# A change to a kernel

A Trainium2 kernel in raw Bass. Each change is traced through the code before it is run; then its result is given, and at the end why.

## The inputs

The reference program's inputs, by name, type and shape:

~~~text
x: float32 [8, 512, 256]
ctx_768: float32 [8, 1024, 192]
L0_xattn_w_q: float32 [256, 1024]
L0_xattn_w_kv: float32 [192, 2048]
L0_xattn_w_out: float32 [1024, 256]
L0_xattn_b_out: float32 [256]
L0_ffn_Wr: float32 [256, 8]
L0_ffn_br: float32 [8]
L0_ffn_W1: float32 [8, 256, 256]
L0_ffn_b1: float32 [8, 256]
L0_ffn_W2: float32 [8, 256, 256]
L0_ffn_b2: float32 [8, 256]
L1_xattn_q_w: float32 [256, 256]
L1_xattn_q_b: float32 [256]
L1_xattn_k_w: float32 [256, 192]
L1_xattn_k_b: float32 [256]
L1_xattn_v_w: float32 [256, 192]
L1_xattn_v_b: float32 [256]
L1_xattn_o_w: float32 [256, 256]
L1_xattn_o_b: float32 [256]
L1_ffn_W_in: float32 [256, 1024]
L1_ffn_b_in: float32 [1024]
L1_ffn_W_out: float32 [1024, 256]
L1_ffn_b_out: float32 [256]
~~~

## The kernel

This version passes the check below. Parts that the changes do not touch are left out, as marked.

~~~python
from contextlib import ExitStack
import concourse.bass as bass
from concourse import mybir
F32 = mybir.dt.float32
F32R = mybir.dt.float32r
I32 = mybir.dt.int32
U32 = mybir.dt.uint32
ALU = mybir.AluOpType
ACT = mybir.ActivationFunctionType
AX = mybir.AxisListType
P = 128
B, NQ, D = 8, 512, 256
# ... lines 13 to 19 left out
NP = H0 // 2
# ... lines 21 to 28 left out
JQ = D // HD1
# ... lines 30 to 42 left out
def pair(b, p):
    return Pair(b, p, p // 2, p % 2)
def pair_in_loop(b, h, u):
    return Pair(b, 2 * h + 1 + u, h + (u + 1) // 2, (1 + u) % 2)
def row_statistics(nc, dve, xb, stats, mv, veps, s_ln, before):
    for qt in range(QT):
        nc.vector.bn_stats(stats[:, qt, :], xb[qt]).then_inc(s_ln, 1)
    dve.wait_ge(s_ln, before + 4)
# ... lines 51 to 53 left out
    dve.wait_ge(s_ln, before + 9)
# ... lines 55 to 63 left out
def first_attention(nc, ident, ones, mhalf, d, wk_parts, ctx_parts, x_next):
    with ExitStack() as ctx:
# ... lines 66 to 69 left out
        def sem(name):
            return ctx.enter_context(nc.semaphore("a0_" + name))
# ... lines 72 to 92 left out
        q_hl = sb("q_hl", [P, 2, 2, NQ], F32R)
        q_hm = sb("q_hm", [P, 2, 2, NQ], F32R)
        prob = sb("prob", [P, RING, 2, NQ])
        prob_sum = sb("prob_sum", [P, 2, NQ])
        o_raw = sb("o_raw", [P, NQ])
        recip = sb("recip", [P, NQ])
        oT = sb("oT", [P, NP, NQ])
        kh_n = sb("kh_n", [P, NK], F32R)
        kl_n = sb("kl_n", [P, NK], F32R)
        ql_n = sb("ql_n", [P, NQ], F32R)
        qz = sb("qz", [P, 2, NQ], F32R)
        mhalves = sb("mhalves", [P, QT, 2, 2])
        mcol = sb("mcol", [P, 2, QT, 2])
        ps_t = [psum(f"t{i}", [P, 2, NQ]) for i in range(2)]
        ps_m = psum("m", [P, 2, 512])
        ps_o = psum("o", [P, NQ])
        ps_x = psum("x", [P, NQ])
        out_banks = [ps_o[:], ps_x[:], ps_m[:, 0, :], ps_m[:, 1, :]]
        s_first = sem("ident_and_first_x")
        s_raw = sem("raw_weights")
        s_wh = sem("weights_high")
        s_wl = sem("weights_low")
        s_ws = sem("wk_parts_stored")
        s_ch = sem("ctx_high")
        s_cl = sem("ctx_low")
        s_cs = sem("ctx_parts_stored")
        s_xin = sem("x_in")
        s_xres = sem("x_res")
        s_xs = sem("x_stored")
        s_const = sem("const")
        s_ctx = sem("ctx_loaded")
        s_w = [sem("w_loaded0"), sem("w_loaded1")]
        s_vp = [sem("v_pair0"), sem("v_pair1")]
        s_ln = sem("ln_steps")
        s_rstd = sem("rstd")
        s_bias = sem("bias_added")
        s_tr = sem("transposed")
        s_xnT = sem("xnT_ready")
        s_vps = sem("v_projected")
        s_va = sem("v_kept_by_act")
        s_vd = sem("v_kept_by_dve")
        s_kq = sem("kq_projected")
        s_hi = sem("kq_split_hi")
        s_lo = sem("kq_split_lo")
        s_stk = sem("kq_stacked")
        s_zero = sem("zero_fills")
        s_mx = sem("max_scores")
        s_max = sem("max_taken")
        s_mcol = sem("max_of_halves")
        s_mrow = sem("max_rows")
        s_mkept = sem("max_rows_kept")
        s_qk = sem("scores")
        s_exp = sem("exp_done")
        s_pv = sem("pv_done")
        s_acc = sem("sums_added")
# ... lines 148 to 153 stand in the diff
        s_x = sem("x_updated")
        ctx_weights = ((ctx_high[:], 0, P), (ctx_low[:], 0, P), (ctx_high[:], 1, P),
                       (ctx_tail[:], 2, P), (ctx_tail[:], 3, P))
        ZEROS = 3
        STACKS = 16 * 12
        raw_v = oT[:, 0:4, :].rearrange("p (c a) n -> p c (a n)", c=2)
        raw_k = oT[:, 4:8, :].rearrange("p (c a) n -> p c (a n)", c=2)
        pieces_k = k_hh[:].rearrange("p u h k -> p (u h) k")
        def split_tasks():
            for raw, out in ((raw_v, wv), (raw_k, pieces_k)):
                yield raw[:, 0, :], out[:, 0, :], None, out[:, 1, :]
                yield raw[0:DC1, 1, :], out[0:DC1, 2, :], out[DC1:P, 2, :], out[0:DC1, 3, :]
        block = ctx.enter_context(nc.Block())
        @block.sync
        def _(sp):
            x_view = d["x"].rearrange("(t p) f -> p t f", p=P)
            x_out = x_next.rearrange("(t p) f -> p t f", p=P)
            sp.dma_start(x_res[:], x_view[:, 0:QT, :]).then_inc(s_first, 16)
            sp.dma_start(ident[:], d["ident"]).then_inc(s_first, 16)
            def load_w(pr, col):
                u = pr.set
                sp.dma_start(wq[:, u], d["wq"][bass.ds(col, 1)].rearrange("a (c k) n -> k (a c) n", k=P)
                             ).then_inc(s_w[u], 16)
                sp.dma_start(wk[:, u, :, :].bitcast(F32),
                             wk_parts[bass.ds(col, 1), :, :, :].rearrange("a p c n -> p (a c) n")
                             ).then_inc(s_w[u], 16)
            def load_weights(nx):
                sp.wait_ge(s_kq, 3 * nx.g - 3)
                load_w(nx, nx.p)
            def load_values(nx):
                sp.wait_ge(s_pv, KT * nx.g)
                sp.dma_start(v_pair[:, nx.set], v_all[:, :, bass.ds(nx.p * P, P)]).then_inc(s_vp[nx.set], 16)
            def stack(nx):
                u = nx.set
                heads = (slice(0, HD0), slice(HD0, P))
                def move(dst, src):
                    sp.dma_start(dst.bitcast(F32), src.bitcast(F32)).then_inc(s_stk, 16)
                sp.wait_ge(s_hi, 3 * nx.g + 1)
                for hd in range(2):
                    move(k_hh[heads[0], u, hd, :], kh_n[heads[hd], :])
                    move(k_hh[heads[1], u, hd, :], kh_n[heads[hd], :])
                sp.wait_ge(s_hi, 3 * nx.g + 3)
                for hd in range(2):
                    move(q_hl[heads[0], u, hd, :], qz[heads[hd], hd, :])
                    move(q_hm[heads[0], u, hd, :], qz[heads[hd], hd, :])
                sp.wait_ge(s_lo, 3 * nx.g + 1)
                for hd in range(2):
                    move(k_lm[heads[0], u, hd, :], kl_n[heads[hd], :])
                sp.wait_ge(s_lo, 3 * nx.g + 3)
                for hd in range(2):
                    move(q_hl[heads[1], u, hd, :], ql_n[heads[hd], :])
            def load_context(b):
                sp.dma_start(ctx_raw[:, 0, :], d["ctxT"][bass.ds(b, 1), 0:P, :].rearrange("a k n -> k (a n)")
                             ).then_inc(s_ctx, 16)
                sp.dma_start(ctx_raw[0:DC1, 1, :],
# ... lines 209 to 213 left out
            def batch(b, first, last):
                if not last:
# ... lines 216 to 224 left out
                load_weights(pair(b, 1))
                load_values(pair(b, 1))
# ... lines 227 to 230 left out
                if not last:
                    sp.wait_ge(s_ln, 14 * (b + 2))
                    load_context(b + 1)
                load_weights(pair(b, 2))
                stack(pair(b, 1))
                load_values(pair(b, 2))
                with sp.Fori(0, NP // 2 - 2) as h:
                    for v in range(2):
                        load_weights(pair_in_loop(b, h, v + 2))
                        stack(pair_in_loop(b, h, v + 1))
                        load_values(pair_in_loop(b, h, v + 2))
                load_weights(pair(b, NP - 1))
                stack(pair(b, NP - 2))
                load_values(pair(b, NP - 1))
                if not last:
                    sp.wait_ge(s_kq, 3 * (NP * (b + 1) - 1))
                    load_w(pair(b + 1, 0), 0)
                stack(pair(b, NP - 1))
                if not last:
                    stack(pair(b + 1, 0))
            load_context(0)
            sp.dma_start(raw_v[:, 0, :], d["wv"][0:P, :]).then_inc(s_raw, 16)
            sp.dma_start(raw_v[0:DC1, 1, :], d["wv"][P:DC, :]).then_inc(s_raw, 16)
            sp.dma_start(raw_k[:, 0, :].rearrange("p (a n) -> p a n", a=NP),
                         d["wk"][:, 0:P, :].rearrange("a k n -> k a n")).then_inc(s_raw, 16)
            sp.dma_start(raw_k[0:DC1, 1, :].rearrange("p (a n) -> p a n", a=NP),
                         d["wk"][:, P:DC, :].rearrange("a k n -> k a n")).then_inc(s_raw, 16)
            sp.dma_start(bout[:], d["bout"]).then_inc(s_const, 16)
            sp.dma_start(wout[:], d["wout"].rearrange("(h p) f -> p h f", p=P)).then_inc(s_const, 16)
            sp.wait_ge(s_wh, 6)
            sp.wait_ge(s_wl, 4)
            sp.wait_ge(s_zero, ZEROS)
            for c in range(4):
                sp.dma_start(wk_parts[:, :, c, :].rearrange("a p n -> p a n"),
                             pieces_k[:, c, :].bitcast(F32).rearrange("p (a n) -> p a n", a=NP)
                             ).then_inc(s_ws, 16)
            sp.wait_ge(s_ws, 64)
            load_w(pair(0, 0), 0)
            stack(pair(0, 0))
            batch(0, True, False)
            with sp.Fori(1, B - 1) as b:
                batch(b, False, False)
            batch(B - 1, False, True)
            store(B - 1)
            sp.wait_ge(s_xs, 16 * B)
            sp.wait_ge(s_cs, 48 * B)
        @block.tensor
        def _(pe):
            def turn_queries(b):
                pe.wait_ge(s_ln, 14 * (b + 1))
                for c in range(DCH):
                    for qt in range(QT):
                        mm = pe.transpose(ps_m[:, c, qt * P:(qt + 1) * P], xn[:, qt, c * P:(c + 1) * P],
                                          ident[:])
                mm.then_inc(s_tr, 1)
            def project_k(pr):
                pe.wait_ge(s_w[pr.set], 32 * pr.loads)
                u = pr.set
                for n in range(2):
                    keys = slice(n * 512, (n + 1) * 512)
                    for context, piece, rows in ctx_weights:
                        mm = pe.matmul(ps_m[:, n, :], wk[0:rows, u, piece, :], context[:, keys],
                                       start=(piece == 0 and context is ctx_weights[0][0]), stop=(piece == 3))
                    mm.then_inc(s_kq, 1)
# ... lines 295 to 301 stand in the diff
                hd, qt, n = c // (MS // 2), c // 2 % QT, c % 2
                if c == 0:
                    pe.wait_ge(s_lo, 3 * pr.g + 1)
                    pe.wait_ge(s_hi, 3 * pr.g + 3)
                elif c >= 2:
                    pe.wait_ge(s_max, MS * pr.g + c - 1)
                pe.matmul(ps_m[:, n, :], qz[:, hd, qt * P:(qt + 1) * P],
                          kh_n[:, n * 512:(n + 1) * 512], start=True, stop=True).then_inc(s_mx, 1)
            def max_rows(pr):
                pe.wait_ge(s_mcol, pr.g + 1)
                pe.wait_ge(s_lo, 3 * pr.g + 3)
                for qt in range(QT):
                    mm = pe.matmul(ps_x[HD0:HD0 + 2, qt * P:(qt + 1) * P], mcol[:, pr.set, qt, :],
                                   ident[:], start=True, stop=True)
                mm.then_inc(s_mrow, 1)
            def scores(pr, t, among=None):
                u = pr.set
                keys = slice(t * P, (t + 1) * P)
                if t == 0:
                    pe.wait_ge(s_stk, STACKS * (pr.g + 1))
                if t >= 2:
                    pe.wait_ge(s_exp, KT * pr.g + t - 1)
                for hd in range(2):
                    pe.matmul(ps_t[t % 2][:, hd, :], k_hh[:, u, hd, keys], q_hl[:, u, hd, :],
                              start=True, stop=False)
                if among is not None:
                    max_scores(*among)
                for hd in range(2):
                    if t == 0:
                        pe.wait_ge(s_mkept, 2 * pr.g + 1 + hd)
                    mm = pe.matmul(ps_t[t % 2][:, hd, :], k_lm[0:HD0 + 2, u, hd, keys],
                                   q_hm[0:HD0 + 2, u, hd, :], start=False, stop=True)
                mm.then_inc(s_qk, 1)
            def probs_v(pr, t):
                pe.wait_ge(s_exp, KT * pr.g + t + 1)
                for hd in range(2):
                    mm = pe.matmul(ps_o[hd * HD0:(hd + 1) * HD0, :],
                                   v_pair[:, pr.set, t, hd * HD0:(hd + 1) * HD0], prob[:, t % RING, hd, :],
                                   start=(t == 0), stop=(t == KT - 1))
                mm.then_inc(s_pv, 1)
            def denominators(pr):
                pe.wait_ge(s_acc, (KT - 1) * (pr.g + 2))
                for hd in range(2):
                    mm = pe.matmul(ps_x[hd * HD0:(hd + 1) * HD0, :], ones[:, 0:HD0],
                                   prob_sum[:, hd, :], start=True, stop=True)
                mm.then_inc(s_den, 1)
            def attend(pr, before, nx, turned=None):
                todo = [(nx, c) for c in range(MS)] if nx is not None else []
                def maxima(count):
                    for _ in range(min(count, len(todo))):
                        max_scores(*todo.pop(0))
                def among():
                    return todo.pop(0) if todo else None
                scores(pr, 0)
# ... lines 356 to 386 stand in the diff
                probs_v(pr, KT - 2)
                probs_v(pr, KT - 1)
            def project_v(b, t):
                if t >= 2:
                    pe.wait_ge(s_va if t % 2 == 0 else s_vd, KT // 2 * b + t // 2)
                for n in range(2):
                    cols = slice(n * 512, (n + 1) * 512)
                    for context, piece, rows in ctx_weights:
                        mm = pe.matmul(ps_t[t % 2][:, n, :], context[:, t * P:(t + 1) * P], wv[0:rows, piece, cols],
                                       start=(piece == 0 and context is ctx_weights[0][0]), stop=(piece == 3))
                mm.then_inc(s_vps, 1)
            def project_out(b):
                pe.wait_ge(s_ot, NP * (b + 1))
                for qt in range(QT):
                    for hp in range(NP):
                        mm = pe.matmul(out_banks[qt][:, 0:D], oT[:, hp, qt * P:(qt + 1) * P],
                                       wout[:, hp, :], start=(hp == 0), stop=(hp == NP - 1))
                    mm.then_inc(s_out, 1)
                pe.wait_ge(s_x, QT * (b + 1))
            def batch(b, last):
                pe.wait_ge(s_va, KT // 2 * (b + 1))
                pe.wait_ge(s_vd, KT // 2 * (b + 1))
                attend(pair(b, 0), None, pair(b, 1))
                with pe.Fori(0, NP // 2 - 1) as h:
                    for u in range(2):
# ... lines 412 to 418 stand in the diff
                    for t in range(KT):
                        if t == 2:
                            pe.wait_ge(s_mkept, 2 * NP * (b + 1) + 2)
                            denominators(pair(b, NP - 1))
                        project_v(b + 1, t)
                project_out(b)
            pe.sem_inc(s_pv, KT)
            pe.sem_inc(s_den, 2)
            pe.wait_ge(s_first, 32)
            turn_queries(0)
            pe.wait_ge(s_xnT, 1)
            pe.wait_ge(s_cl, 2)
            pe.wait_ge(s_wl, 2)
            first = pair(0, 0)
            for t in range(KT):
                project_v(0, t)
                if t == KT // 2 - 1:
                    project_k(first)
                    project_q(first, None)
                for c in FIRST_MAXIMA.get(t, []):
                    max_scores(first, c)
            max_rows(first)
            pe.wait_ge(s_const, 32)
            pe.wait_ge(s_sel, 4)
            with pe.Fori(0, B - 1) as b:
                batch(b, False)
            batch(B - 1, True)
        @block.scalar
        def _(act):
            def exps(pr, t):
                act.wait_ge(s_qk, KT * pr.g + t + 1)
                act.wait_ge(s_pv, KT * (pr.g + 1) + t - RING + 1)
                act.wait_ge(s_acc, (KT - 1) * (pr.g + 1) + (max(t - RING, 1) if t >= RING else t - RING + 1))
                nc.scalar.activation(prob[:, t % RING], ps_t[t % 2][:, :, :], ACT.Exp,
                                     scale=SCALE0).then_inc(s_exp, 1)
            def split_high_k(nx):
                act.wait_ge(s_kq, 3 * nx.g + 2)
                nc.scalar.copy(kh_n[:], ps_m[:].rearrange("p a n -> p (a n)")).then_inc(s_hi, 1)
            def split_high_q(nx):
                act.wait_ge(s_kq, 3 * nx.g + 3)
                for hd in range(2):
                    rows = slice(hd * HD0, (hd + 1) * HD0)
                    nc.scalar.copy(qz[rows, hd, :], ps_x[rows, :]).then_inc(s_hi, 1)
            def keep_max_rows(nx):
                act.wait_ge(s_mrow, nx.g + 1)
                for hd in range(2):
                    nc.scalar.copy(q_hm[HD0:HD0 + 2, nx.set, hd, :], ps_x[HD0:HD0 + 2, :]).then_inc(s_mkept, 1)
            def keep_o(pr):
# ... lines 467 to 472 stand in the diff
                    out, whole = ctx_high[:], ctx_raw[:, 0, :]
# ... lines 474 to 480 stand in the diff
                        if t == 2:
# ... lines 482 to 494 stand in the diff
                keep_o(pr)
            def keep_turned(b):
                act.wait_ge(s_tr, b + 1)
                nc.scalar.copy(xnT[:], ps_m[:]).then_inc(s_xnT, 1)
            def keep_v(b, t):
# ... lines 500 to 519 stand in the diff
                    nc.scalar.mul(k_lm[HD0:HD0 + 2, u, hd, :],
                                  ident[HD0:HD0 + 2, HD0 + hd:HD0 + hd + 1].to_broadcast([2, NK]), -1.0
                                  ).then_inc(s_sel, 1)
            for c in range(2):
                split_context_high(0, c)
            act.wait_ge(s_raw, 64)
            for whole, high, second, _low in split_tasks():
                nc.scalar.copy(high, whole).then_inc(s_wh, 1)
                if second is not None:
                    nc.scalar.copy(second, whole).then_inc(s_wh, 1)
            keep_turned(0)
            keep_v(0, 0)
            keep_v(0, 2)
            act.wait_ge(s_ws, 64)
            first = pair(0, 0)
            act.wait_ge(s_zero, ZEROS)
            split_high_k(first)
            split_high_q(first)
            keep_v(0, 4)
            keep_v(0, 6)
            keep_max_rows(first)
            with act.Fori(0, B - 1) as b:
                batch(b, False)
            batch(B - 1, True)
        @block.vector
        def _(dve):
            rows = [x_in[:, qt, :] for qt in range(QT)]
            first_rows = [x_res[:, qt, :] for qt in range(QT)]
            def split_context_low(b, c):
                dve.wait_ge(s_ch, 2 * b + c + 1)
                if c == 0:
                    low, whole, high = ctx_low[:], ctx_raw[:, 0, :], ctx_high[:]
                else:
                    low, whole, high = ctx_tail[DC1:P, :], ctx_raw[0:DC1, 1, :], ctx_tail[0:DC1, :]
                nc.vector.tensor_tensor(low, whole, high, ALU.subtract).then_inc(s_cl, 1)
            def split_low(nx):
                dve.wait_ge(s_hi, 3 * nx.g + 1)
                nc.vector.tensor_tensor(kl_n[:], ps_m[:].rearrange("p a n -> p (a n)"), kh_n[:],
                                        ALU.subtract).then_inc(s_lo, 1)
                for hd in range(2):
                    dve.wait_ge(s_hi, 3 * nx.g + 2 + hd)
                    rows = slice(hd * HD0, (hd + 1) * HD0)
                    nc.vector.tensor_tensor(ql_n[rows, :], ps_x[rows, :], qz[rows, hd, :],
                                            ALU.subtract).then_inc(s_lo, 1)
            def take_max(nx, c):
                dve.wait_ge(s_mx, MS * nx.g + c + 1)
                hd, qt, n = c // (MS // 2), c // 2 % QT, c % 2
                nc.vector.tensor_reduce(mhalves[:, qt, hd, n:n + 1], ps_m[:, n, :],
                                        AX.X, ALU.max).then_inc(s_max, 1)
            def join_max(nx):
# ... lines 570 to 578 stand in the diff
                nc.vector.tensor_tensor(oT[:, pr.p, :] if isinstance(pr.p, int) else
                                        oT[:, bass.ds(pr.p, 1), :].rearrange("p a n -> p (a n)"),
                                        o_raw[:], recip[:], ALU.mult).then_inc(s_ot, 1)
            def attend(before, nx, split=None):
                if before is not None:
                    invert(before)
                    normalise(before)
                if nx is not None:
                    split_low(nx)
                    for c in range(MS):
                        if split is not None and c == MS // 2:
                            split_context_low(split, 0)
                        take_max(nx, c)
                    join_max(nx)
                    if split is not None:
                        split_context_low(split, 1)
            def keep_v(b, t):
                dve.wait_ge(s_vps, KT * b + t + 1)
                nc.vector.tensor_copy(v_all[:, t, :], ps_t[1][:].rearrange("p a n -> p (a n)")
                                      ).then_inc(s_vd, 1)
            def batch(b, last):
                if not last:
                    dve.wait_ge(s_tr, b + 1)
                    dve.wait_ge(s_xin, 16 * (b + 1))
                    normalise_rows(nc, dve, rows, stats, mv, veps, rstd, xn, s_ln, s_rstd,
                                   b + 1, b + 2)
                attend(None, pair(b, 1))
                with dve.Fori(0, NP // 2 - 2) as h:
                    attend(pair_in_loop(b, h, -1), pair_in_loop(b, h, 1))
                    attend(pair_in_loop(b, h, 0), pair_in_loop(b, h, 2))
                attend(pair(b, NP - 4), pair(b, NP - 2))
                attend(pair(b, NP - 3), pair(b, NP - 1), split=None if last else b + 1)
                attend(pair(b, NP - 2), None if last else pair(b + 1, 0))
                if not last:
                    dve.wait_ge(s_vp[0], 16 * (NP // 2) * (b + 1))
                    dve.wait_ge(s_vp[1], 16 * (NP // 2) * (b + 1))
                    keep_v(b + 1, 1)
                invert(pair(b, NP - 1))
                normalise(pair(b, NP - 1))
                if not last:
                    for t in range(3, KT, 2):
                        keep_v(b + 1, t)
                dve.wait_ge(s_bias, b + 1)
                for qt in range(QT):
                    dve.wait_ge(s_out, QT * b + qt + 1)
                    nc.vector.tensor_tensor(x_res[:, qt, :], out_banks[qt][:, 0:D], x_res[:, qt, :], ALU.add
                                            ).then_inc(s_x, 1)
            dve.wait_ge(s_first, 32)
            normalise_rows(nc, dve, first_rows, stats, mv, veps, rstd, xn, s_ln, s_rstd, 0, 1)
            for c in range(2):
                split_context_low(0, c)
            for n, (whole, high, _second, low) in enumerate(split_tasks()):
                dve.wait_ge(s_wh, n // 2 * 3 + n % 2 + 1)
                nc.vector.tensor_tensor(low, whole, high, ALU.subtract).then_inc(s_wl, 1)
            first = pair(0, 0)
# ... lines 634 to 645 left out
        def _(pool):
# ... lines 647 to 657 left out
            def add_probs(g):
                acc = prob_sum[:]
                for t in range(1, KT):
                    pool.wait_ge(s_exp, KT * g + t + 1)
                    if t == 1:
                        pool.wait_ge(s_den, g + 2)
# ... lines 664 to 667 left out
            def batch(b, last):
                if not last:
# ... lines 670 to 681 left out
def experts(nc, x_sb, ident, mhalf, d, x_before):
    with ExitStack() as ctx:
# ... lines 684 to 687 left out
        def sem(name):
            return ctx.enter_context(nc.semaphore("e_" + name))
# ... lines 690 to 765 left out
        def _(pe):
# ... lines 767 to 782 left out
            def two_batches(i, last):
                for u in range(2):
# ... lines 785 to 796 left out
                    if not (last and u):
# ... lines 798 to 812 left out
        def _(act):
            def keep_turned(b):
                act.wait_ge(s_tr, b + 1)
                nc.scalar.copy(xnT[:, :, bass.ds(b * NQ, NQ)], ps_tr[:]).then_inc(s_xnT, 1)
            def two_batches(i, last):
                for u in range(2):
# ... lines 819 to 826 left out
                    if not (last and u):
# ... lines 828 to 872 left out
        def _(pool):
# ... lines 874 to 878 left out
            def two_batches(i, last):
                for u in range(2):
                    b = 2 * i + u
                    if not (last and u):
# ... lines 883 to 898 left out
def second_attention(nc, x_sb, ident, mhalf, d, ctx_parts, x_dram, spare, s_win, s_xs):
    with ExitStack() as ctx:
# ... lines 901 to 904 left out
        def sem(name):
            return ctx.enter_context(nc.semaphore("a1_" + name))
# ... lines 907 to 934 left out
        recip = sb("recip", [P, JQ])
# ... lines 936 to 942 left out
        ps_x = psum("x", [P, NQ])
        out_banks = [ps_o[:], ps_x[:], ps_m[:, 0, :], ps_m[:, 1, :]]
# ... lines 945 to 968 left out
        s_qk = sem("scores")
# ... lines 970 to 972 left out
        s_rec = sem("recip_done")
        s_on = sem("o_normalised")
        s_otr = sem("o_transposed")
        s_ot = sem("oT_ready")
# ... lines 977 to 1057 left out
        def _(pe):
            def turn_queries(b, c):
                pe.wait_ge(s_ln, 14 * (b + 1))
                for qt in range(QT):
                    mm = pe.transpose(ps_x[:, qt * P:(qt + 1) * P], xn[:, qt, c * P:(c + 1) * P], ident[:])
                mm.then_inc(s_tr, 1)
            def project(G, n, c, between=None):
                if c > 0:
                    pe.wait_ge(s_lo, 3 * G + c)
                if c < 2:
                    keys = slice(c * 512, (c + 1) * 512)
                    for step, (context, piece, rows) in enumerate(ctx_weights):
                        mm = pe.matmul(ps_x[:], wvp[0:rows, piece, n, :], context[:, keys],
# ... lines 1071 to 1074 left out
                else:
                    pe.matmul(ps_x[:], wqp[:, 0, n, :], xnT[:, 0, :], start=True, stop=False)
                    if between:
                        between(1)
                    pe.matmul(ps_x[:], wqp[:, 1, n, :], xnT[:, 1, :], start=False, stop=True).then_inc(s_kq, 1)
# ... lines 1080 to 1088 left out
            def max_rows(G, u):
                pe.wait_ge(s_mc, G + 1)
                for qt in range(QT):
                    mm = pe.matmul(ps_x[3 * QD:3 * QD + GH, qt * P:(qt + 1) * P], mcol[:, u, qt, :], ident[:],
                                   start=True, stop=True)
                mm.then_inc(s_mrow, 1)
            def scores(G, u, t, j):
                keys = slice(t * P, (t + 1) * P)
                if t > 0:
                    pe.wait_ge(s_exp, 2 * KT * G + 2 * t + j - 1)
                else:
                    pe.wait_ge(s_mkept, 2 * G + 1 + j)
                for h in range(2):
                    mm = pe.matmul(ps_t[j][:, h, :], vs[:, u, 2 * j + h, keys], qs[:, u, 2 * j + h, :],
                                   start=True, stop=True)
                mm.then_inc(s_qk, 1)
            def probs_v(G, n, t):
                pe.wait_ge(s_exp, 2 * KT * G + 2 * t + 2)
                for h in range(GH):
                    mm = pe.matmul(ps_o[QD * h:QD * (h + 1), :], v_all[:, t, GH * n + h, :],
                                   prob[:, t % RB, h, :], start=(t == 0), stop=(t == KT - 1))
                mm.then_inc(s_pv, 1)
            def attend(b, n, left):
                G, u = NG * b + n, n % 2
                todo = list(range(CMB)) if n < NG - 1 or left else []
                def maxima(count):
                    for _ in range(min(count, len(todo))):
                        max_scores(G + 1, (n + 1) % 2, todo.pop(0))
                ahead = n < NG - 2 or left
                maxima(2)
                pe.wait_ge(s_st[u], STACK * (2 * b + n // 2 + 1))
                for t in range(KT):
                    odd = t in (1, 3, 5)
                    if odd:
                        maxima(1)
                    scores(G, u, t, 0)
                    maxima(1)
                    scores(G, u, t, 1)
                    if t < KT - 1:
                        maxima(1)
                    if t == 1:
                        pe.wait_ge(s_oraw, G)
                    if t >= 1:
                        probs_v(G, n, t - 1)
                        if t < KT - 1:
                            maxima(1)
                    if ahead and n == 2 and t in (0, 2):
                        if t == 2:
                            pe.wait_ge(s_lo, 3 * (G + 2) + 1)
                        turn_queries(b + 1, t // 2)
                    if odd:
                        if ahead:
                            if n == 2 and t < 5:
                                pe.wait_ge(s_xnT, DCH * (b + 1) + t // 2 + 1)
                                pe.wait_ge(s_ctx, 48 * (b + 2))
                            project(G + 2, (n + 2) % NG, t // 2, maxima)
                        else:
                            maxima(1)
                        maxima(1)
                assert not todo
                if n < NG - 1 or left:
                    if ahead:
                        pe.wait_ge(s_lo, 3 * (G + 3))
                    max_rows(G + 1, (n + 1) % 2)
                probs_v(G, n, KT - 1)
# ... lines 1154 to 1167 left out
            def batch(b, left):
                pe.wait_ge(s_vk, KT * (b + 1))
                for n in range(NG):
                    attend(b, n, left)
# ... lines 1172 to 1179 left out
                pe.wait_ge(s_ot, b + 1)
# ... lines 1181 to 1213 left out
        def _(act):
# ... lines 1215 to 1219 left out
            def split_high(G, n, c):
# ... lines 1221 to 1223 left out
                nc.scalar.activation(out, ps_x[:], ACT.Identity,
                                     bias=(bvp if c < 2 else bqp)[:, n:n + 1]).then_inc(s_hi, 1)
            def keep_turned(b, c):
                act.wait_ge(s_tr, DCH * b + c + 1)
                nc.scalar.copy(xnT[:, c, :].rearrange("p (j r) -> p r j", j=JQ),
                               ps_x[:].rearrange("p (r j) -> p r j", j=JQ)).then_inc(s_xnT, 1)
            def keep_max_rows(G, u):
                act.wait_ge(s_mrow, G + 1)
                for j in range(2):
                    nc.scalar.copy(qs[3 * QD:3 * QD + GH, u, 2 * j:2 * j + 2, :],
                                   ps_x[3 * QD:3 * QD + GH, :].unsqueeze(1).to_broadcast([GH, 2, NQ])
                                   ).then_inc(s_mkept, 1)
            def attend(b, n, left):
                G, u = NG * b + n, n % 2
                ahead = n < NG - 2 or left
                if ahead:
                    act.wait_ge(s_st[u], STACK * (2 * b + n // 2 + 1))
                for t in range(KT):
                    exps(G, t, 0)
                    exps(G, t, 1)
                    if ahead and n == 2 and t in (0, 2):
                        keep_turned(b + 1, t // 2)
                    if ahead and t in (1, 3, 5):
                        split_high(G + 2, (n + 2) % NG, t // 2)
                if n < NG - 1 or left:
                    keep_max_rows(G + 1, (n + 1) % 2)
            def batch(b, left):
                for n in range(NG):
                    attend(b, n, left)
                act.wait_ge(s_otr, b + 1)
                nc.scalar.copy(oT[:], ps_m[:]).then_inc(s_ot, 1)
            act.wait_ge(s_raw, 64)
            for whole, high, second, _low in split_tasks():
                nc.scalar.copy(high, whole).then_inc(s_wh, 1)
                if second is not None:
                    nc.scalar.copy(second, whole).then_inc(s_wh, 1)
# ... lines 1260 to 1277 left out
        def _(dve):
            def rows_of(b):
                return [x_sb[:, bass.ds(b * QT + qt, 1), :].rearrange("p a f -> p (a f)") for qt in range(QT)]
            def split_low(G, n, c):
# ... lines 1282 to 1285 left out
                nc.vector.scalar_tensor_tensor(low, ps_x[:], (bvp if c < 2 else bqp)[:, n:n + 1], high,
# ... lines 1287 to 1300 left out
            def divide(G, n):
                dve.wait_ge(s_oraw, G + 1)
                nc.vector.reciprocal(recip[:], o_rows[:, :, HD1]).then_inc(s_rec, 1)
                dve.wait_ge(s_rec, G + 1)
                nc.vector.tensor_tensor(o_n[:, n, :].rearrange("p (j f) -> p j f", j=JQ), o_rows[:, :, 0:HD1],
                                        recip[:].unsqueeze(2).to_broadcast([P, JQ, HD1]), ALU.mult
                                        ).then_inc(s_on, 1)
            def attend(b, n, left):
                G, u = NG * b + n, n % 2
                ahead = n < NG - 2 or left
                if n < NG - 1 or left:
                    for c in range(CMB):
                        if c == 2 and n > 0:
                            keep_o(G - 1)
                        if c == 5 and n > 0:
                            divide(G - 1, n - 1)
                        if ahead and c in LOWS:
                            if c == LOWS[0]:
                                dve.wait_ge(s_st[u], STACK * (2 * b + n // 2 + 1))
                            split_low(G + 2, (n + 2) % NG, LOWS.index(c))
                        take_max(G + 1, (n + 1) % 2, c)
                    combine(G + 1, (n + 1) % 2)
                elif n > 0:
                    keep_o(G - 1)
                    divide(G - 1, n - 1)
# ... lines 1326 to 1332 left out
            def batch(b, left):
                for n in range(NG):
                    attend(b, n, left)
# ... lines 1336 to 1388 left out
def round_clipped(nc, dve, out, in_, scale, least, most, sem, before):
    nc.vector.tensor_scalar(out, in_, scale, least, ALU.mult, ALU.max).then_inc(sem, 1)
    dve.wait_ge(sem, before + 1)
    nc.vector.tensor_scalar(out, out, most, MAGIC, ALU.min, ALU.add).then_inc(sem, 1)
    dve.wait_ge(sem, before + 2)
    nc.vector.tensor_scalar(out, out, MAGIC, None, ALU.subtract).then_inc(sem, 1)
def quantised_layer(nc, ident, ones, mhalf, d, x_dram, out, spare, s_win, s_xs):
    x_view = x_dram.rearrange("(t p) f -> p t f", p=P)
    out_view = out.rearrange("(t p) f -> p t f", p=P)
    with ExitStack() as ctx:
        def sb(name, shape, dt=F32, to=ctx):
            return to.enter_context(nc.sbuf_tensor("f_" + name, shape, dt))
        def quantise_weights(dve, w, whole, top, s, inv, loaded, need, s_wq):
# ... lines 1402 to 1407 left out
            nc.vector.reciprocal(s[:], top[:]).then_inc(s_wq, 1)
# ... lines 1409 to 1411 left out
            nc.vector.reciprocal(inv[:], s[:]).then_inc(s_wq, 1)
# ... lines 1413 to 1423 left out
        def sem(name):
            return ctx.enter_context(nc.semaphore("f_" + name))
# ... lines 1426 to 1441 left out
        def whole_amax(block, key, cols, steps, turned):
            part, row, low, every, scale, inv = amax[key]
            @block.tensor
            def _(pe):
                pe.wait_ge(steps, 1)
                pe.transpose(ps_a[0:1, 0:P], part[:], ident[:]).then_inc(turned, 1)
                pe.wait_ge(steps, 3)
                pe.matmul(ps_a[:, P:P + 1], ones[0:1, :], low[:], start=True, stop=True).then_inc(turned, 1)
            @block.vector
            def _(dve):
                nc.vector.tensor_reduce(part[:], cols[:], AX.X, ALU.max).then_inc(steps, 1)
                dve.wait_ge(turned, 1)
# ... lines 1454 to 1456 left out
                dve.wait_ge(turned, 2)
                nc.vector.tensor_copy(every[:], ps_a[:, P:P + 1]).then_inc(steps, 1)
                dve.wait_ge(steps, 4)
                nc.vector.reciprocal(every[:], every[:]).then_inc(steps, 1)
# ... lines 1461 to 1463 left out
                nc.vector.reciprocal(inv[:], scale[:]).then_inc(steps, 1)
# ... lines 1465 to 1467 left out
        with ExitStack() as ab:
            win = sb("win", [P, DCH, FF], F32R, to=ab)
            xnT = sb("xnT", [P, DCH, B * NQ], to=ab)
            with ExitStack() as a:
# ... lines 1472 to 1490 left out
                with nc.Block() as block:
# ... lines 1492 to 1526 left out
                    def _(act):
                        for r in range(2):
                            act.wait_ge(s_wt, r + 1)
                            nc.scalar.copy(win[:, :, r * 512:(r + 1) * 512], ps_w[:]).then_inc(s_wk, 1)
                        with act.Fori(0, B) as b:
                            act.wait_ge(s_tr, b + 1)
                            nc.scalar.copy(xnT[:, :, bass.ds(b * NQ, NQ)], ps_tr[:]).then_inc(s_xnT, 1)
# ... lines 1534 to 1582 left out
            with nc.Block() as block:
# ... lines 1584 to 1617 left out
                def _(pe):
                    with pe.Fori(0, B // 2) as i:
                        for u in range(2):
                            b = 2 * i + u
                            pe.wait_ge(s_xlo, b + 1)
                            for ft in range(FFT):
# ... lines 1624 to 1627 left out
                                for c in range(DCH):
                                    for part in (x_high, x_low):
                                        mm = pe.matmul(ps_h[:, ft % 4, :], win[:, c, ft * P:(ft + 1) * P],
                                                       part[:, u, c, :], start=(c == 0 and part is x_high),
                                                       stop=(c == DCH - 1 and part is x_low))
# ... lines 1633 to 1676 left out
        with nc.Block() as block:
# ... lines 1678 to 1696 left out
            def _(dve):
# ... lines 1698 to 1717 left out
                def batch(b, u, before, after):
                    for k in range(CH):
# ... lines 1720 to 1725 left out
                        if before and k == 1:
# ... lines 1727 to 1875 left out
~~~

## The check

Each version is built for the chip and then run in the instruction-level simulator with its race detector on. The run must end, and the outputs must be finite and agree with the reference within bounds. A version can fail by a data race, a semaphore race, a deadlock, NaN or inf, wrong values, a read of memory that it has not written, or a refusal by the build. The simulator fills memory that was never written with NaN and refuses most reads of bytes that still belong to an earlier tile. The race detector takes semaphore waits and drains, with what follows from them, as order. Queue order serves between TensorE's matmuls and transposes, except in the row-tile case below; on another engine it does not order a compute instruction's write after an earlier compute instruction's read, whatever the distance. It also counts as data races, when nothing orders them, two engines on one PSUM bank and 32-partition quadrant, reads included; two matmuls from different row tiles of one tiling mode into one bank and quadrant; and two Pool instructions in which different Q7 cores both read or both write the same 16 partitions, the cores being counted from each operand's start partition. A wait on an engine's compute instruction covers its earlier compute instructions. Most reads of SBUF or PSUM bytes last written under another tensor's name are refused, padding included.

## Change 1, to the kernel above

~~~diff
--- before.py
+++ after.py
@@ -148,6 +148,7 @@
         s_sel = sem("selectors")
         s_oraw = sem("o_raw_kept")
         s_den = sem("den_done")
+        s_dkept = sem("den_kept")
         s_rec = sem("recip_done")
         s_ot = sem("oT_ready")
         s_out = sem("out_projected")
@@ -295,7 +296,7 @@
             def project_q(pr, before):
                 u = pr.set
                 if before is not None:
-                    pe.wait_ge(s_rec, before.g + 1)
+                    pe.wait_ge(s_dkept, before.g + 1)
                 pe.matmul(ps_x[:], wq[:, u, 0, :], xnT[:, 0, :], start=True, stop=False)
                 pe.matmul(ps_x[:], wq[:, u, 1, :], xnT[:, 1, :], start=False, stop=True).then_inc(s_kq, 1)
             def max_scores(pr, c):
@@ -356,31 +357,35 @@
                 if turned is not None:
                     turn_queries(turned)
                 scores(pr, 1)
-                if before is not None:
-                    denominators(before)
                 if turned is not None:
                     pe.wait_ge(s_xnT, turned + 1)
                     pe.wait_ge(s_cl, 2 * (turned + 1))
                 if nx is not None:
                     project_k(nx)
                 scores(pr, 2)
-                if nx is not None:
-                    project_q(nx, before)
-                scores(pr, 3)
                 pe.wait_ge(s_vp[pr.set], 16 * pr.loads)
+                if before is not None:
+                    denominators(before)
                 pe.wait_ge(s_oraw, pr.g)
                 probs_v(pr, 0)
                 probs_v(pr, 1)
+                scores(pr, 3)
+                if nx is not None:
+                    project_q(nx, before)
+                scores(pr, 4)
                 maxima(2)
-                for t in (4, 6):
-                    scores(pr, t, among())
-                    maxima(2)
-                    scores(pr, t + 1, among())
-                    maxima(2)
-                    probs_v(pr, t - 2)
-                    probs_v(pr, t - 1)
-                    if t == 4:
-                        maxima(2)
+                scores(pr, 5, among())
+                maxima(2)
+                probs_v(pr, 2)
+                probs_v(pr, 3)
+                maxima(2)
+                scores(pr, 6, among())
+                maxima(2)
+                scores(pr, 7, among())
+                maxima(2)
+                probs_v(pr, 4)
+                probs_v(pr, 5)
+                maxima(3)
                 assert not todo
                 if nx is not None:
                     max_rows(nx)
@@ -412,7 +417,7 @@
                         attend(pair_in_loop(b, h, u), pair_in_loop(b, h, u - 1), pair_in_loop(b, h, u + 1))
                 if last:
                     attend(pair(b, NP - 1), pair(b, NP - 2), None)
-                    pe.wait_ge(s_rec, NP * b + NP - 1)
+                    pe.wait_ge(s_dkept, NP * b + NP - 1)
                     denominators(pair(b, NP - 1))
                 else:
                     attend(pair(b, NP - 1), pair(b, NP - 2), pair(b + 1, 0), turned=b + 1)
@@ -467,6 +472,10 @@
                 act.wait_ge(s_pv, KT * (pr.g + 2))
                 act.wait_ge(s_ot, pr.g)
                 nc.scalar.copy(o_raw[:], ps_o[:]).then_inc(s_oraw, 1)
+            def keep_den(pr):
+                act.wait_ge(s_den, pr.g + 3)
+                act.wait_ge(s_ot, pr.g)
+                nc.scalar.copy(recip[:], ps_x[:]).then_inc(s_dkept, 1)
             def split_context_high(b, c):
                 act.wait_ge(s_ctx, 32 * (b + 1))
                 if c == 0:
@@ -474,7 +483,7 @@
                 else:
                     out, whole = ctx_tail[0:DC1, :], ctx_raw[0:DC1, 1, :]
                 nc.scalar.copy(out, whole).then_inc(s_ch, 1)
-            def attend(pr, nx, turned=None, split=None):
+            def attend(pr, before, nx, turned=None, split=None):
                 for t in range(KT):
                     exps(pr, t)
                     if split is not None and t in (2, 7):
@@ -482,13 +491,15 @@
                             act.wait_ge(s_kq, 3 * NP * split)
                             act.wait_ge(s_cs, 48 * split)
                         split_context_high(split, t // 7)
+                    if t == 2 and before is not None:
+                        keep_den(before)
                     if nx is None:
                         continue
                     if t == 0 and turned is not None:
                         keep_turned(turned)
                     if t == 1:
                         split_high_k(nx)
-                    if t == 2:
+                    if t == 3:
                         split_high_q(nx)
                 if nx is not None:
                     keep_max_rows(nx)
@@ -500,20 +511,23 @@
                 act.wait_ge(s_vps, KT * b + t + 1)
                 nc.scalar.copy(v_all[:, t, :], ps_t[0][:].rearrange("p a n -> p (a n)")).then_inc(s_va, 1)
             def batch(b, last):
-                attend(pair(b, 0), pair(b, 1))
+                attend(pair(b, 0), None, pair(b, 1))
                 with act.Fori(0, NP // 2 - 2) as h:
                     for u in range(2):
-                        attend(pair_in_loop(b, h, u), pair_in_loop(b, h, u + 1))
-                attend(pair(b, NP - 3), pair(b, NP - 2))
-                attend(pair(b, NP - 2), pair(b, NP - 1), split=None if last else b + 1)
+                        attend(pair_in_loop(b, h, u), pair_in_loop(b, h, u - 1), pair_in_loop(b, h, u + 1))
+                attend(pair(b, NP - 3), pair(b, NP - 4), pair(b, NP - 2))
+                attend(pair(b, NP - 2), pair(b, NP - 3), pair(b, NP - 1), split=None if last else b + 1)
                 if last:
-                    attend(pair(b, NP - 1), None)
+                    attend(pair(b, NP - 1), pair(b, NP - 2), None)
+                    keep_den(pair(b, NP - 1))
                 else:
-                    attend(pair(b, NP - 1), pair(b + 1, 0), turned=b + 1)
+                    attend(pair(b, NP - 1), pair(b, NP - 2), pair(b + 1, 0), turned=b + 1)
                     act.wait_ge(s_vp[0], 16 * (NP // 2) * (b + 1))
                     act.wait_ge(s_vp[1], 16 * (NP // 2) * (b + 1))
                     for t in range(0, KT, 2):
                         keep_v(b + 1, t)
+                        if t == 0:
+                            keep_den(pair(b, NP - 1))
             act.wait_ge(s_first, 32)
             for hd in range(2):
                 for u in range(2):
@@ -570,9 +584,8 @@
                 dve.wait_ge(s_max, MS * (nx.g + 1))
                 nc.vector.tensor_reduce(mcol[:, nx.set], mhalves[:], AX.X, ALU.max).then_inc(s_mcol, 1)
             def invert(pr):
-                dve.wait_ge(s_den, pr.g + 3)
-                dve.wait_ge(s_ot, pr.g)
-                nc.vector.reciprocal(recip[:], ps_x[:]).then_inc(s_rec, 1)
+                dve.wait_ge(s_dkept, pr.g + 1)
+                nc.vector.reciprocal(recip[:], recip[:]).then_inc(s_rec, 1)
             def normalise(pr):
                 dve.wait_ge(s_rec, pr.g + 1)
                 dve.wait_ge(s_oraw, pr.g + 1)
~~~

### Trace

1. Hunks in order.
- New semaphore `s_dkept`.
- `project_q` waits on `s_dkept >= before.g + 1` instead of `s_rec`. It guards PSUM `ps_x`.
- PE `attend`: `denominators(before)` moves behind `scores(pr, 2)`; `probs_v` 0 and 1 come before `scores(pr, 3)`; `project_q` comes after it; the `maxima` schedule is unrolled.
- PE last batch waits on `s_dkept`.
- New ACT `keep_den` copies `ps_x` to `recip`.
- ACT `attend` takes `before`; `keep_den(before)` runs at t == 2, behind the `split` block; `split_high_q` moves to t == 3.
- ACT `batch` passes `before`, with extra `keep_den` calls for pair NP-1.
- DVE `invert` waits on `s_dkept` and takes the reciprocal in place.

2. Maxima count. `take_max` uses `hd = c // (MS // 2)` and `qt = c // 2 % QT`, with two halves n. With two heads and four q tiles, MS is 16. New list: 2, then `scores` 5 gives 3, 5, 7, `scores` 6 gives 8, 10, `scores` 7 gives 11, 13, and `maxima(3)` gives 16. The old list was 2+1+2+1+2+2+1+2+1+2 = 16. `assert not todo` holds.

3. Is `recip` ordered? ACT `keep_den(g)` waits on `s_den >= g + 3`. PE starts with `sem_inc(s_den, 2)`, so that value is met by denominators(g). It also waits on `s_ot >= g`, so normalise(g-1), the last reader of `recip`, is done, and with it the reciprocal before it. DVE waits on `s_dkept >= g + 1`, writes in place, and `normalise` waits on `s_rec >= g + 1`. The bytes are written before they are read, under the same name. A ScalarE copy from PSUM to fp32 SBUF is legal, as is a VectorE SBUF reciprocal.

4. Is `ps_x` ordered? Its earlier reader before denominators(before) is `keep_max_rows(pr)`, and `scores(pr, 0)` waits on `s_mkept` for both heads. ACT then reads it in `keep_den`. PE overwrites it in `project_q` only after `s_dkept >= before.g + 1`. `max_rows` follows `s_lo >= 3g + 3`. DVE no longer reads the bank at `invert`. For pair NP-1 in a middle batch, denominators comes after `s_mkept >= 2*NP*(b+1)+2`, and `project_out` writes the bank only after `s_ot >= NP*(b+1)`, which follows from rec and dkept. No PSUM conflict shows here.

5. Pool: `add_probs(g)` at t = 1 waits on `s_den >= g + 2`, met by denominators(g-1). That matmul needs only `s_acc >= (KT-1)*(g+1)`, sums of the previous pair. RING is in lines left out, but exp2 needs at most `probs_v` 0 or sums of this pair, and PE issues both behind `scores(pr, 2)`, which needs only exp 0. No cycle arises from the move itself.

6. Ordinary middle trip, pair g with before g-1 and nx g+1. ACT: exp0, exp1, `split_high_k`, exp2, `keep_den(g-1)`, exp3, `split_high_q`. PE: scores 0, 1, project_k, scores 2, denominators(g-1), probs_v 0 and 1, scores 3, then `project_q` waiting on `s_dkept >= g`. `keep_den(g-1)` needs only denominators and `s_ot >= g-1`, and DVE has finished normalise(g-2) in its previous attend. `split_high_q` needs `s_kq >= 3(g+1)+3`, issued on PE before it is needed. It runs through.

7. Does the same hold in the trip with `split`? ACT calls `attend(pair(b, NP - 2), pair(b, NP - 3), pair(b, NP - 1), split=None if last else b + 1)`. For b = 0, split = 1. At t == 2, after exp2, the code goes first through `if split is not None and t in (2, 7):`, whose t == 2 branch has `act.wait_ge(s_kq, 3 * NP * split)`, that is `s_kq >= 3*NP`. Only behind this block stands `if t == 2 and before is not None: keep_den(before)`.

8. Which instruction brings `s_kq` to 3*NP? `project_k` adds 2 (one per n) and `project_q` adds 1, so pair g ends at 3g + 3. This agrees with `split_high_q` waiting on `3 * nx.g + 3`, and the start-up increments shown touch only `s_pv` and `s_den`. The pair with g = NP-1 reaches 3*NP only with its `project_q`. That is nx of this very trip; after its `project_k` the count is 3*NP - 1.

9. What does that `project_q` wait on? PE runs `project_q(pair(0, NP-1), before=pair(0, NP-3))`, with `pe.wait_ge(s_dkept, before.g + 1)` = NP-2. Earlier `keep_den` calls covered pairs 0 to NP-4, giving `s_dkept` = NP-3. The increment to NP-2 comes only from `keep_den(pair(0, NP-3))`, which ACT has not reached, being stopped at `s_kq >= 3*NP`. Could another engine raise either one? `s_dkept` is incremented only in `keep_den` on ACT, `s_kq` only in the PE projections. In the old code the PE wait was on `s_rec`, from DVE, so ACT could stand there safely.

10. So ACT waits for PE and PE waits for ACT, on any timing, in batch 0. The ACT queue is in order, so `keep_den` cannot pass the wait. Pool and DVE stop behind them: DVE in `invert` at `s_dkept`.

11. Remaining places. Tail of the last batch: PE waits on `s_dkept >= NP*b+NP-1`, met by keep_den(NP-2) at t == 2 with split None; then keep_den(NP-1) after `keep_o`. This is consistent. Middle batch end: ACT `keep_v(b+1, 0)`, then `keep_den`; PE issues project_v 0 and 1, denominators, then project_v 2, which needs `s_va` for t = 0 only. DVE keeps v 1, then inverts. No cycle.

12. Weighing: ordering of `recip` and `ps_x` closes, with no race found before the stop. The cycle between `act.wait_ge(s_kq, 3 * NP * split)` and `pe.wait_ge(s_dkept, before.g + 1)` is certain on every schedule and is met in the first batch. The forecast is a hang.

Verdict before the run: it deadlocks (chance of passing: 3 in 100).

### Result

The version deadlocked.

~~~text
DeadlockException: Deadlock detected!
simulate(): machine quiescent with 14 timeline(s) still parked — deadlock:
  Core 0: PE waits for ACT, ACT waits for PE.
  The program has branches, so an instruction said to be still to come may never run.
  Core 0: PE is stuck at I-1468 (Matmult, kernel.py:300): a0_den_kept (Sem143) is 5 and must be >= 6. ACT I-2799 (TensorCopy, kernel.py:478) adds 1 on each pass of its loop, and ACT is stuck in that loop at I-3123; 11 more instructions would add to it.
  Core 0: ACT is stuck at I-3123 (RegisterAlu, just before kernel.py:485): a0_kq_projected (Sem126) is 23 and must be >= 24. PE I-1019 (Matmult, kernel.py:293) adds 1 on each pass of its loop, and PE is stuck in that loop at I-1468; 20 more instructions would add to it.
  Core 0: DVE is stuck at I-4226 (Reciprocal, kernel.py:588): a0_den_kept (Sem143) is 5 and must be >= 6. ACT I-2799 (TensorCopy, kernel.py:478) adds 1 on each pass of its loop, and ACT is stuck in that loop at I-3123; 11 more instructions would add to it.
  Core 0: PL is stuck at I-4879 (RegisterAlu, just before kernel.py:679): a0_exp_done (Sem137) is 51 and must be >= 52. ACT I-2648 (Activation, kernel.py:457) adds 1 on each pass of its loop, and ACT is stuck in that loop at I-3123; 95 more instructions would add to 
~~~

## Trying a fix

Step 9 found this cycle. Its NP-2 is the message's 6: PE at kernel.py:300 sees a0_den_kept 5. Its 3*NP is 24: ACT, just before kernel.py:485, sees a0_kq_projected 23. Calling `keep_den(before)` ahead of the `split` block breaks it and keeps the new schedule.

~~~diff
--- before.py
+++ after.py
@@ -487,4 +487,6 @@
                 for t in range(KT):
                     exps(pr, t)
+                    if t == 2 and before is not None:
+                        keep_den(before)
                     if split is not None and t in (2, 7):
                         if t == 2:
@@ -492,6 +494,4 @@
                             act.wait_ge(s_cs, 48 * split)
                         split_context_high(split, t // 7)
-                    if t == 2 and before is not None:
-                        keep_den(before)
                     if nx is None:
                         continue
~~~

ACT now raises `s_dkept` before it waits for `s_kq`. PE reaches `project_q` with only exps 0 to 2 done, since `scores(pr, 3)` needs exp 1 and `probs_v(pr, 1)` exp 2, so the count 24 arrives. No semaphore count changes. The remaining risk is a hidden fault in the turned trip or batch end, which the first stop kept from running, or in left-out Pool lines. Chance of passing: 90 in 100.

The patched version passed the check.

The passing run confirms the cure in the simulator; the patched version was not run on a chip. Only the `split` trip changes its order. Nothing of the change is given up: the first context copy already had to wait for that `project_q`, which needs `keep_den`. The code shows no other place to mend. The forecast's "`probs_v(pr, 1)` exp 2" is false: its wait, `KT * pr.g + t + 1`, is met by exp 1.

## Why change 1 failed

The rule comes from the code: one engine's queue cannot pass a wait that depends on its own later instruction. In the original kernel PE waited there on `s_rec`, which DVE raised, so ACT could stand at `s_kq`.

The cycle is in the semaphore waits themselves, so a chip would hang too (not run); the Trainium skill's page on debugging hangs names unsatisfiable semaphore waits as a cause.

The trace in hindsight. The forecast was right, and steps 7 to 9 decided it. Step 10's DVE stop in `invert` is confirmed as well.

One side step is false. Step 5 says of `probs_v` 0 and this pair's sums that "PE issues both"; the sums are issued by Pool in `add_probs`. RING stands in left-out lines, so that step's closing was partly a guess. The passing run of the patched version bears out steps 5 and 11 in finding no further cycle, in the simulator.

To carry over. When a wait is moved from one engine's semaphore to another's, look for every wait that stands before the new increment on that engine's queue, in the special trips as well. Check that none of them needs, directly or through another engine, the instruction now waiting or one behind it on its queue.
